# A change to a kernel

A Trainium2 kernel in raw Bass. Each change is traced through the code before it is run; then its result is given, and at the end why.

## The inputs

From the reference program:

~~~python
kernel_name = 'mk_rec_standalone_d1_rec_r8_f6c60e'
_drawn_inputs = setup_inputs
def setup_inputs(seed: int=0):
    np.random.seed(seed)
    _w = jnp.asarray
    def _rec_inputs():
        import jax
        import jax.numpy as jnp
        _rk = jax.random.key(seed)
        r_x = -0.000520686 + 1.00062 * jax.random.normal(jax.random.fold_in(_rk, 1), (512, 32, 32), jnp.float32)
        return r_x
    r_x = _rec_inputs()
    def _L0_rec_setup():
        import jax, jax.numpy as jnp
        import numpy as np
        def _cin(x, Ws, bs):
            B, F, D = x.shape
            h = x
            directs = []
            n_layers = len(Ws)
            for i, (W, b) in enumerate(zip(Ws, bs)):
                O = W.shape[0]
                H = h.shape[1]
                z = jnp.einsum('bhd,bmd,ohm->bod', h, x, W.reshape(O, H, F))
                z = jax.nn.relu(z + b[None, :, None])
                if i < n_layers - 1:
                    half = O // 2
                    h, direct = (z[:, :half, :], z[:, half:, :])
                else:
                    direct = z
                directs.append(direct)
            out = jnp.concatenate(directs, axis=1)
            return jnp.sum(out, axis=-1)
        key = jax.random.key(seed)
        ks = jax.random.split(key, 4)
        B, F, D = (256, 32, 32)
        x = jax.random.normal(ks[0], (B, F, D), dtype=jnp.float32)
        W0 = jax.random.normal(ks[1], (128, 32 * F), dtype=jnp.float32) * 0.05
        W1 = jax.random.normal(ks[2], (128, 64 * F), dtype=jnp.float32) * 0.05
        W2 = jax.random.normal(ks[3], (1, 64 * F), dtype=jnp.float32) * 0.05
        return {'x': x, 'W0': W0, 'b0': jnp.zeros((128,), jnp.float32), 'W1': W1, 'b1': jnp.zeros((128,), jnp.float32), 'W2': W2, 'b2': jnp.zeros((1,), jnp.float32)}
    _L0_rec_all = _L0_rec_setup()
    _L0_rec_in = {k: v for k, v in _L0_rec_all.items() if k in ('W0', 'b0', 'W1', 'b1', 'W2', 'b2')}
    del _L0_rec_all
    return {'r_x': r_x, 'L0_rec_W0': _L0_rec_in['W0'], 'L0_rec_b0': _L0_rec_in['b0'], 'L0_rec_W1': _L0_rec_in['W1'], 'L0_rec_b1': _L0_rec_in['b1'], 'L0_rec_W2': _L0_rec_in['W2'], 'L0_rec_b2': _L0_rec_in['b2']}
def setup_inputs(seed=0):
    import zlib
    import numpy as np
    out = dict(_drawn_inputs(seed))
    spreads = {'L0_rec_b0': (0.0, 0.1), 'L0_rec_b1': (0.0, 0.1)}
    factors = {}
    for name, (base, spread) in spreads.items():
        noise = np.random.default_rng([zlib.crc32(name.encode()), seed]).standard_normal(out[name].shape)
        drawn = base * np.exp(spread * noise) if base else spread * noise
        out[name] = jnp.asarray(drawn.astype(out[name].dtype))
    for name, factor in factors.items():
        out[name] = (out[name] * factor).astype(out[name].dtype)
    return out
~~~

## The kernel

This version passes the check below. Lines that stand in the diff are not repeated here, as marked.

~~~python
from contextlib import ExitStack
import concourse.bass as bass
from concourse import mybir
F32 = mybir.dt.float32
F32R = mybir.dt.float32r
BF16 = mybir.dt.bfloat16
ALU = mybir.AluOpType
ACT = mybir.ActivationFunctionType
AX_X = mybir.AxisListType.X
P = 128
FIELDS = 32
D = 32
CHUNK = 512
PAIR = 2 * CHUNK
HALF = 64
T0 = 5
T1 = 16
SLOTS = T0 + T1
SYM_ROWS = 16 * FIELDS + FIELDS // 2
# ... lines 20 to 26 stand in the diff
LAYER2_TILE = 5
# ... lines 28 to 35 stand in the diff
    def __init__(self, i, k, last=False):
        first = T0 if last else 0
        self.k, self.i = k, i
        self.layer1 = k >= T0
        self.pair = i if self.layer1 else i + 1
        self.tile = k - T0 if self.layer1 else k
        self.before = T0 + SLOTS * i + (k - first)
        self.done = self.before + 1
        self.ring = (T0 + (SLOTS * i if last else 0) + k - first) % RING
        if self.layer1 and self.tile < 2:
            self.spread_free = None if isinstance(i, int) and i == 0 else self.before - 1 - (T0 - first)
        else:
            self.spread_free = self.before - 1
        self.on_vector = k in LO_ON_VECTOR
        self.stacked = k == STACKED
        self.lo = (count_lo(T0 - 1, self.on_vector) + count_lo(SLOTS - 1, self.on_vector) * i
                   + count_lo(k, self.on_vector, first))
class FirstSlot(Slot):
    def __init__(self, k):
        self.k, self.layer1, self.pair, self.tile = k, False, 0, k
        self.before, self.done = k, k + 1
        self.ring = k % RING
        self.on_vector = k in LO_ON_VECTOR
        self.stacked = k == STACKED
        self.lo = count_lo(k, self.on_vector)
def cin_kernel(nc, x, x_wrapped, x_cols, w0_straight, w0_mirrored, b0, w1, b1, w2, b2, sel, ident, pick_b, out):
    n_cols = x.shape[1]
# ... lines 63 to 69 stand in the diff
            return ctx.enter_context(nc.sbuf_tensor(name, shape, dt))
        def psum(name, shape):
            return ctx.enter_context(nc.psum_tensor(name, shape, F32))
        def sem(name):
            return ctx.enter_context(nc.semaphore(name))
        w0a = sb("w0a", [P, T0, P])
        w0b = sb("w0b", [P, T0, P])
        w1s = sb("w1s", [P, T1, P])
        w0_hi = sb("w0_hi", [P, T0, P], F32R)
        w0_lo = sb("w0_lo", [P, STACKED, P], F32R)
        w1_hi = sb("w1_hi", [P, T1, P], F32R)
        w1_lo = sb("w1_lo", [P, T1, P], F32R)
        w2s = sb("w2s", [HALF, FIELDS])
        b0s = sb("b0s", [P, 1])
        b1s = sb("b1s", [P, 1])
        b2s = sb("b2s", [P, 1])
# ... lines 86 to 93 stand in the diff
        xt = sb("xt", [P, n_cols // P * FIELDS])
        prod = sb("prod", [P, RING, PAIR])
        hi = sb("hi", [P, RING, PAIR], F32R)
        lo = sb("lo", [P, RING, PAIR], F32R)
        h1 = sb("h1", [P, PAIR])
        h2 = sb("h2", [HALF, PAIR])
        direct = sb("direct", [P, PAIR])
        sums = sb("sums", [P, samples + B_PAIR])
        v = sb("v", [P, BLOCKS * FIELDS])
        z2_in = sb("z2_in", [P, BLOCKS * pairs])
        z2 = sb("z2", [P, BLOCKS * pairs])
        res = sb("res", [P, 4, P + 1])
        xe = psum("xe", [P, 2, 2, CHUNK])
# ... lines 107 to 121 stand in the diff
        xp_loaded = sem("xp_loaded")
        layer0_loaded = sem("layer0_loaded")
        xt_loaded = sem("xt_loaded")
        xe_ready = sem("xe_ready")
        prod_ready = sem("prod_ready")
        hi_ready = sem("hi_ready")
        lo_vector_ready = sem("lo_vector_ready")
        lo_pool_ready = sem("lo_pool_ready")
        slot_done = sem("slot_done")
        h1_ready = sem("h1_ready")
        direct0_ready = sem("direct0_ready")
        direct1_ready = sem("direct1_ready")
        h2_ready = sem("h2_ready")
        direct_summed = sem("direct_summed")
        u_ready = sem("u_ready")
        v_ready = sem("v_ready")
        z2_summed = sem("z2_summed")
        z2_ready = sem("z2_ready")
        turned = sem("turned")
        z2_final = sem("z2_final")
        res_ready = sem("res_ready")
        stored = sem("stored")
# ... lines 144 to 213 stand in the diff
                    mm = pe.matmul(xe[:, slot.tile % 2, c, :], sels[:, slot.tile, :], xp[:, c * CHUNK:(c + 1) * CHUNK],
                                   start=True, stop=True)
                mm.then_inc(xe_ready, 1)
            def contract(slot, c):
                acc = acc1 if slot.layer1 else acc0
                w_hi, w_lo, tiles = (w1_hi, w1_lo, T1) if slot.layer1 else (w0_hi, w0_lo, T0)
                cols = slice(c * CHUNK, (c + 1) * CHUNK)
                if c == 0:
                    pe.wait_ge(hi_ready, slot.done)
                    if slot.stacked:
                        pe.wait_ge(lo_vector_ready if slot.on_vector else lo_pool_ready, slot.lo)
                first, final = slot.tile == 0, slot.tile == tiles - 1
                if slot.stacked:
                    mm = pe.matmul(acc[:, c, :], w_hi[:, slot.tile, :], hi[:, slot.ring, cols], start=False, stop=True)
                    if c == 1:
                        mm.then_inc(slot_done, 1)
                    return
                pe.matmul(acc[:, c, :], w_hi[:, slot.tile, :], hi[:, slot.ring, cols], start=first, stop=False)
                pe.matmul(acc[:, c, :], w_lo[:, slot.tile, :], hi[:, slot.ring, cols], start=False, stop=False)
                if c == 0:
                    pe.wait_ge(lo_vector_ready if slot.on_vector else lo_pool_ready, slot.lo)
                mm = pe.matmul(acc[:, c, :], w_hi[:, slot.tile, :], lo[:, slot.ring, cols], start=False, stop=final)
                if c == 1:
                    mm.then_inc(slot_done, 1)
            def layer2(i, place, free):
                pe.wait_ge(prod_ready, free)
                pe.wait_ge(h2_ready, i + 1)
                for a in range(BLOCKS):
# ... lines 242 to 247 stand in the diff
                after = [] if is_last else [Slot(i + 1, k, before_last) for k in range(T0 if before_last else 0, SLOTS)]
                ahead = slots[AHEAD:] + after[:AHEAD]
                for n, slot in enumerate(slots):
                    if slot.k == 0:
                        pe.wait_ge(h1_ready, 2 * (i + 1))
                        pe.wait_ge(direct0_ready, i + 1)
# ... lines 254 to 259 stand in the diff
                        spread(ahead[n])
                    for c in range(2):
                        contract(slot, c)
                    if slot.layer1 and slot.tile == LAYER2_TILE and not is_first:
                        layer2(i - 1, (slot.tile + 1 + AHEAD) % 2, slot.done + AHEAD - 1)
            pe.wait_ge(w_hi_ready, 1)
            pe.wait_ge(w_lo_ready, 2)
            opening = [FirstSlot(k) for k in range(T0)]
# ... lines 268 to 308 stand in the diff
                if slot.layer1:
                    dve.wait_ge(xe_ready, T1 * slot.pair + slot.tile + 1)
                    spread = xe[:, slot.tile % 2, :, :].rearrange("p c n -> p (c n)")
                    dve.tensor_tensor(prod[:, slot.ring, :], spread, h1[:, :], ALU.mult).then_inc(prod_ready, 1)
                else:
                    dve.tensor_tensor(prod[:, slot.ring, :], x_shifted[:, slot.tile, :], x4[:, :],
                                      ALU.mult).then_inc(prod_ready, 1)
            def make_lo(slot):
                dve.wait_ge(hi_ready, slot.done)
                rows = slice(2 * FIELDS, 3 * FIELDS) if slot.stacked else slice(0, P)
                to = hi if slot.stacked else lo
                dve.tensor_tensor(to[rows, slot.ring, :], prod[rows, slot.ring, :], hi[rows, slot.ring, :].bitcast(F32),
                                  ALU.subtract).then_inc(lo_vector_ready, 1)
            def slots_of(slots, after):
                for n, slot in enumerate(slots):
                    multiply(slot)
                    if n >= LO_LAG and slots[n - LO_LAG].on_vector:
                        make_lo(slots[n - LO_LAG])
                    after(slot)
                for slot in slots[-LO_LAG:]:
                    if slot.on_vector:
                        make_lo(slot)
            def sum_direct(i, rows):
                dve.tensor_reduce(sums[rows, bass.ds(i * B_PAIR, B_PAIR)],
                                  direct[rows, :].rearrange("p (b d) -> p b d", d=D), AX_X, ALU.add).then_inc(direct_summed, 1)
            def layer2(i, place):
                dve.wait_ge(u_ready, i + 1)
                dve.tensor_tensor(v[:, :], xe[:, place, 0, 0:BLOCKS * FIELDS],
                                  xt[:, bass.ds(i * (BLOCKS * FIELDS), BLOCKS * FIELDS)], ALU.mult).then_inc(v_ready, 1)
                dve.wait_ge(v_ready, i + 1)
                dve.tensor_reduce(z2_in[:, bass.ds(i * BLOCKS, BLOCKS)], v[:, :].rearrange("p (a m) -> p a m", m=FIELDS),
                                  AX_X, ALU.add).then_inc(z2_summed, 1)
            def body(i, is_first=False, is_last=False):
# ... lines 342 to 349 stand in the diff
                            dve.wait_ge(direct1_ready, i)
                        sum_direct(i, slice(0, HALF) if is_first else slice(0, P))
                        if not is_first:
                            layer2(i - 1, (slot.tile + 1) % 2)
                if is_last:
                    dve.wait_ge(h1_ready, 2 * (i + 1))
# ... lines 356 to 367 stand in the diff
                body(i)
            body(last, is_last=True)
# ... lines 370 to 379 stand in the diff
        def _(pool):
            def slots_of(slots):
                for slot in slots:
                    if not slot.on_vector:
                        pool.wait_ge(hi_ready, slot.done)
# ... lines 385 to 455 stand in the diff
    import numpy as np
    import ml_dtypes
    import concourse.bacc as bacc
    from concourse.bass_utils import run_bass_kernel_spmd
    samples, fields, d = r_x.shape
    x = np.ascontiguousarray(np.asarray(r_x).transpose(1, 0, 2)).reshape(fields, samples * d)
    x_cols = np.ascontiguousarray(x.reshape(fields, -1, P).transpose(2, 1, 0)).reshape(P, -1)
    w0 = np.asarray(L0_rec_W0).reshape(P, fields, fields)
    straight = np.zeros((P, T0, P), w0.dtype)
    mirrored = np.zeros((P, T0, P), w0.dtype)
    for s in range(17):
        m = np.arange(fields if s < 16 else fields // 2)
        for copy in range(3 if s == 16 else 1):
            rows = (s % 4 + copy) * fields + m
            straight[rows, s // 4] = w0[:, m, (m + s) % fields].T
            if s:
                mirrored[rows, s // 4] = w0[:, (m + s) % fields, m].T
    w1 = np.asarray(L0_rec_W1).reshape(P, HALF, T1, 2).transpose(3, 1, 2, 0)
    w1 = np.ascontiguousarray(w1).reshape(P, T1, P)
    sel = np.zeros((PARTS, fields, T1, P), np.float32)
    for t in range(T1):
        for half in range(2):
            sel[:, 2 * t + half, t, half * HALF:(half + 1) * HALF] = 1
    sel = sel.reshape(PARTS * fields, T1, P).astype(ml_dtypes.bfloat16)
    ident = np.eye(P, dtype=np.float32)
    pick_b = np.repeat(np.eye(4, dtype=np.float32), d, axis=0)
    arrays = {
        "x": x, "x_wrapped": np.concatenate([x, x[:fields // 2]]), "x_cols": x_cols, "w0_straight": straight, "w0_mirrored": mirrored,
        "b0": np.asarray(L0_rec_b0).reshape(P, 1), "w1": w1, "b1": np.asarray(L0_rec_b1).reshape(P, 1),
        "w2": np.asarray(L0_rec_W2), "b2": np.ascontiguousarray(np.broadcast_to(np.asarray(L0_rec_b2).reshape(1, 1), (P, 1))),
        "sel": sel, "ident": ident, "pick_b": pick_b,
    }
    nc = bacc.Bacc("TRN2", target_bir_lowering=False, num_devices=1)
    ins = {n: nc.dram_tensor(f"in_{n}", v.shape, mybir.dt.from_np(v.dtype), kind="ExternalInput").ap()
           for n, v in arrays.items()}
    out = nc.dram_tensor("out_0", (samples, P + 1), F32, kind="ExternalOutput").ap()
    cin_kernel(nc, *ins.values(), out)
    r = run_bass_kernel_spmd(nc, [{f"in_{n}": v for n, v in arrays.items()}], core_ids=[0])
    return r.results[0]["out_0"]
~~~

## The check

Each version is built for the chip and then run in the instruction-level simulator with its race detector on. The run must end, and the outputs must be finite and agree with the reference within bounds. A version can fail by a data race, a semaphore race, a deadlock, NaN or inf, wrong values, a read of memory that it has not written, or a refusal by the build. The simulator fills memory that was never written with NaN and refuses most reads of bytes that still belong to an earlier tile. The race detector takes semaphore waits and drains, with what follows from them, as order. Queue order serves between TensorE's matmuls and transposes, except in the row-tile case below; on another engine it does not order a compute instruction's write after an earlier compute instruction's read, whatever the distance. It also counts as data races, when nothing orders them, two engines on one PSUM bank and 32-partition quadrant, reads included; two matmuls from different row tiles of one tiling mode into one bank and quadrant; and two Pool instructions in which different Q7 cores both read or both write the same 16 partitions, the cores being counted from each operand's start partition. A wait on an engine's compute instruction covers its earlier compute instructions. Most reads of SBUF or PSUM bytes last written under another tensor's name are refused, padding included.

## Change 1, to the kernel above

~~~diff
--- before.py
+++ after.py
@@ -20,7 +20,6 @@
 PARTS = 3
 RING = 7
 AHEAD = 4
-GROUP = 4
 LO_ON_VECTOR = (1, 4, 7, 9, 14, 16, 19)
 LO_LAG = 2
 B_PAIR = PAIR // D
@@ -28,8 +27,10 @@
 BLOCKS = PAIR // P
 Q = PAIR // 4
 STACKED = T0 - 1
-PARTS_AT = {T0 + 5 * g + 2 * step: (step, g + 1) for g in range(3) for step in range(PARTS)}
-CUTS = {T0 + 5 * g + 2 * step + 1: (step, g + 1) for g in range(3) for step in range(PARTS - 1)}
+ROUND_AT = {6: 0, 9: 1, 12: 2}
+REST_AT = {7: 0, 10: 1}
+DIRECT0_AT = 18
+H2_AT, DIRECT1_AT = 3, 4
 def count_lo(k, on_vector, first=0):
     return sum((s in LO_ON_VECTOR) == on_vector for s in range(first, k + 1))
 class Slot:
@@ -63,7 +64,6 @@
     pairs = n_cols // PAIR
     last = pairs - 1
     q_cols = n_cols // 4
-    group_cols = GROUP * Q
     samples = n_cols // D
     with ExitStack() as ctx:
         def sb(name, shape, dt=F32):
@@ -86,8 +86,9 @@
         sels = sb("sels", [PARTS * FIELDS, T1, P], BF16)
         idents = sb("idents", [P, P])
         pick_bs = sb("pick_bs", [P, 4])
-        xq = sb("xq", [P, 2, group_cols])
-        xq_parts = sb("xq_parts", [P, PARTS, group_cols], BF16)
+        xq = sb("xq", [P, Q])
+        xq_parts = sb("xq_parts", [P, PARTS, Q], BF16)
+        x_rest = sb("x_rest", [PARTS * FIELDS, PAIR])
         xp = sb("xp", [PARTS * FIELDS, PAIR], BF16)
         x4 = sb("x4", [P, PAIR])
         x_shifted = sb("x_shifted", [P, T0, PAIR])
@@ -107,15 +108,17 @@
         acc0 = psum("acc0", [P, 2, CHUNK])
         acc1 = psum("acc1", [P, 2, CHUNK])
         parts_dram = nc.dram_tensor("parts_scratch", (P, PARTS, q_cols), BF16, kind="Internal").ap()
-        x_shifted_zeroed = sem("x_shifted_zeroed")
         w0_loaded = sem("w0_loaded")
         w1_loaded = sem("w1_loaded")
         small_loaded = sem("small_loaded")
+        sel_loaded = sem("sel_loaded")
         final_loaded = sem("final_loaded")
         w0_summed = sem("w0_summed")
         w_hi_ready = sem("w_hi_ready")
         w_lo_ready = sem("w_lo_ready")
-        xq_loaded = [sem(f"xq_loaded{place}") for place in range(2)]
+        first_part_ready = sem("first_part_ready")
+        first_rest_ready = sem("first_rest_ready")
+        xq_loaded = sem("xq_loaded")
         part_ready = sem("part_ready")
         rest_ready = sem("rest_ready")
         parts_stored = sem("parts_stored")
@@ -144,70 +147,58 @@
         block = ctx.enter_context(nc.Block())
         x_q = x.rearrange("m (q j i) -> j m q i", j=4, i=Q)
         parts_q = parts_dram.rearrange("(j m) r n -> r m j n", j=4)
-        n_groups = pairs // GROUP
-        layer0_dmas = 4 + 4 + 3
+        layer0_dmas = 1 + 4 + 1
+        x4_source = bass.AP(x.tensor, 0, [[0, 4], [n_cols, FIELDS], [1, n_cols]])
+        last_source = bass.AP(x_wrapped.tensor, FIELDS // 2 * n_cols, [[0, 4], [n_cols, FIELDS], [1, n_cols]])
         @block.sync
         def _(sp):
-            def load_xq(g):
-                if g >= 2:
-                    sp.wait_ge(part_ready, PARTS * (g - 1))
-                for j in range(4):
-                    sp.dma_start(xq[j * FIELDS:(j + 1) * FIELDS, g % 2, :].rearrange("p (q i) -> p q i", i=Q),
-                                 x_q[j][:, g * GROUP:(g + 1) * GROUP, :]).then_inc(xq_loaded[g % 2], 16)
+            def load_xq(q):
+                sp.dma_start(xq[:, :], x_q[:, :, bass.ds(q, 1), :]).then_inc(xq_loaded, 16)
             def load_parts(q):
+                sp.wait_ge(parts_stored, 16 * q)
+                sp.wait_ge(xe_ready, T1 * q)
                 for r in range(PARTS):
                     sp.dma_start(xp[r * FIELDS:(r + 1) * FIELDS, :].rearrange("p (j i) -> p j i", i=Q),
                                  parts_q[r][:, :, bass.ds(q * Q, Q)]).then_inc(xp_loaded, 16)
             def load_layer0(q):
                 cols = bass.ds(q * PAIR, PAIR)
+                sp.dma_start(x4[:, :], x4_source[:, :, cols]).then_inc(layer0_loaded, 16)
                 for j in range(4):
                     rows = slice(j * FIELDS, (j + 1) * FIELDS)
-                    sp.dma_start(x4[rows, :], x[:, cols]).then_inc(layer0_loaded, 16)
                     for_tiles = bass.AP(x_wrapped.tensor, j * n_cols, [[n_cols, FIELDS], [4 * n_cols, STACKED], [1, n_cols]])
                     sp.dma_start(x_shifted[rows, 0:STACKED, :], for_tiles[:, :, cols]).then_inc(layer0_loaded, 16)
-                    if j < 3:
-                        rest = slice(j * FIELDS, j * FIELDS + FIELDS // 2)
-                        sp.dma_start(x_shifted[rest, STACKED, :], x[FIELDS // 2:, cols]).then_inc(layer0_loaded, 16)
-            sp.wait_ge(x_shifted_zeroed, 1)
+                sp.dma_start(x_shifted[:, STACKED, :], last_source[:, :, cols]).then_inc(layer0_loaded, 16)
+            def refill(q):
+                sp.wait_ge(prod_ready, T0 + SLOTS * (q - 2) + T0)
+                load_layer0(q)
+                sp.wait_ge(part_ready, PARTS * (q - 1))
+                load_xq(q)
+                load_parts(q - 1)
             load_layer0(0)
-            sp.dma_start(w0a[:, :, :], w0_straight).then_inc(w0_loaded, 16)
-            sp.dma_start(w0b[:, :, :], w0_mirrored).then_inc(w0_loaded, 16)
-            load_xq(0)
-            sp.dma_start(w1s[:, :, :], w1).then_inc(w1_loaded, 16)
-            sp.dma_start(b0s[:, :], b0).then_inc(small_loaded, 16)
+            load_xq(1)
             sp.dma_start(b1s[:, :], b1).then_inc(small_loaded, 16)
             sp.dma_start(w2s[:, :], w2.rearrange("a (h m) -> (a h) m", m=FIELDS)).then_inc(small_loaded, 16)
             sp.dma_start(b2s[:, :], b2).then_inc(small_loaded, 16)
-            sp.dma_start(sels[:, :, :], sel).then_inc(small_loaded, 16)
-            sp.wait_ge(parts_stored, 16)
-            load_parts(0)
             sp.wait_ge(prod_ready, T0)
+            sp.wait_ge(first_rest_ready, 1)
             load_layer0(1)
-            load_xq(1)
-            load_xq(2)
             sp.dma_start(xt[:, :], x_cols).then_inc(xt_loaded, 16)
             sp.dma_start(idents[:, :], ident).then_inc(final_loaded, 16)
             sp.dma_start(pick_bs[:, :], pick_b).then_inc(final_loaded, 16)
-            load_xq(3)
-            def refill(q):
-                sp.wait_ge(prod_ready, T0 + SLOTS * (q - 2) + T0)
-                load_layer0(q)
-                sp.wait_ge(xe_ready, T1 * (q - 1))
-                load_parts(q - 1)
-            refill(2)
-            sp.wait_ge(parts_stored, 16 * n_groups)
-            with sp.Fori(3, pairs) as q:
+            with sp.Fori(2, pairs) as q:
                 refill(q)
-            sp.wait_ge(xe_ready, T1 * last)
             load_parts(last)
-            sp.wait_ge(res_ready, 9)
+            sp.wait_ge(res_ready, 3)
             sp.dma_start(out.rearrange("(q r) c -> q r c", r=4), res[:, :, :]).then_inc(stored, 16)
             sp.wait_ge(stored, 16)
         @block.tensor
         def _(pe):
             def spread(slot):
                 if slot.tile == 0:
-                    pe.wait_ge(xp_loaded, 16 * PARTS * (slot.pair + 1))
+                    if isinstance(slot.pair, int) and slot.pair == 0:
+                        pe.wait_ge(first_part_ready, 4)
+                    else:
+                        pe.wait_ge(xp_loaded, 16 * PARTS * slot.pair)
                 if slot.spread_free is not None:
                     pe.wait_ge(prod_ready, slot.spread_free)
                 for c in range(2):
@@ -242,6 +233,14 @@
                     mm = pe.matmul(xe[:, place, 0, a * FIELDS:(a + 1) * FIELDS], h2[:, a * P:(a + 1) * P], w2s[:, :],
                                    start=True, stop=True)
                 mm.then_inc(u_ready, 1)
+            def turn(half, summed):
+                pe.wait_ge(direct_summed, summed)
+                rows = slice(half * HALF, (half + 1) * HALF)
+                for r in range(4):
+                    start = half * B_PAIR + r
+                    mm = pe.transpose((acc0, acc1)[half][:, 0, r * HALF:(r + 1) * HALF],
+                                      sums[rows, start:start + samples - 3:4], idents[rows, rows])
+                mm.then_inc(turned, 1)
             def body(i, is_first=False, is_last=False, before_last=False):
                 first_k = T0 if is_last else 0
                 slots = [Slot(i, k, is_last) for k in range(first_k, SLOTS)]
@@ -254,6 +253,8 @@
                     if slot.k == T0 and not is_first:
                         pe.wait_ge(direct1_ready, i)
                         pe.wait_ge(h2_ready, i)
+                    if is_last and slot.k == SLOTS - 1:
+                        turn(0, pairs)
                     if n < len(ahead) and ahead[n].layer1:
                         if slot.layer1 and slot.tile == LAYER2_TILE + 1 and not is_first:
                             pe.wait_ge(v_ready, i)
@@ -268,41 +269,24 @@
             for slot in opening:
                 for c in range(2):
                     contract(slot, c)
-            pe.wait_ge(w_hi_ready, 2)
-            pe.wait_ge(w_lo_ready, 3)
-            pe.wait_ge(small_loaded, 16 * 5)
+            pe.wait_ge(w_hi_ready, 3)
+            pe.wait_ge(w_lo_ready, 4)
+            pe.wait_ge(sel_loaded, 16)
             body(0, is_first=True)
             with pe.Fori(1, last - 1) as i:
                 body(i)
             body(last - 1, before_last=True)
+            pe.wait_ge(final_loaded, 32)
             body(last, is_last=True)
             layer2(last, 0, T0 + SLOTS * last + T1)
-            pe.wait_ge(final_loaded, 32)
-            pe.wait_ge(direct_summed, pairs + 1)
-            for r in range(4):
-                if r >= 2:
-                    pe.wait_ge(res_ready, 2 * (r - 1))
-                for half in range(2):
-                    rows = slice(half * HALF, (half + 1) * HALF)
-                    start = half * B_PAIR + r
-                    mm = pe.transpose((acc0, acc1)[half][:, r % 2, 0:HALF],
-                                      sums[rows, start:start + samples - 3:4], idents[rows, rows])
-                mm.then_inc(turned, 1)
+            turn(1, pairs + 1)
             pe.wait_ge(z2_ready, 1)
             pe.matmul(xe[:, 1, 0, 0:4], z2[:, :], pick_bs[:, :], start=True, stop=True).then_inc(z2_final, 1)
         @block.vector
         def _(dve):
-            dve.memset(x_shifted[:, STACKED, :], 0.0).then_inc(x_shifted_zeroed, 1)
-            def cut(step, g):
-                dve.wait_ge(part_ready, PARTS * g + step + 1)
-                dve.tensor_tensor(xq[:, g % 2, :], xq[:, g % 2, :], xq_parts[:, step, :], ALU.subtract).then_inc(rest_ready, 1)
-            dve.wait_ge(w0_loaded, 32)
-            dve.tensor_tensor(w0a[:, :, :], w0a[:, :, :], w0b[:, :, :], ALU.add).then_inc(w0_summed, 1)
-            dve.wait_ge(w_hi_ready, 1)
-            dve.tensor_tensor(w0_lo[:, :, :], w0a[:, 0:STACKED, :], w0_hi[:, 0:STACKED, :].bitcast(F32), ALU.subtract).then_inc(w_lo_ready, 1)
-            mid = slice(FIELDS, 2 * FIELDS)
-            dve.tensor_tensor(w0_hi[mid, STACKED, :], w0a[mid, STACKED, :], w0_hi[mid, STACKED, :].bitcast(F32),
-                              ALU.subtract).then_inc(w_lo_ready, 1)
+            def take_off(step, q):
+                dve.wait_ge(part_ready, PARTS * (q - 1) + step + 1)
+                dve.tensor_tensor(xq[:, :], xq[:, :], xq_parts[:, step, :], ALU.subtract).then_inc(rest_ready, 1)
             def multiply(slot):
                 if not isinstance(slot.done, int) or slot.done > RING:
                     dve.wait_ge(slot_done, slot.done - RING)
@@ -342,8 +326,8 @@
                 def after(slot):
                     if slot.k == T0 - 1:
                         dve.wait_ge(h1_ready, 2 * (i + 1))
-                    if is_first and slot.k in CUTS:
-                        cut(*CUTS[slot.k])
+                    if not is_last and slot.k in REST_AT:
+                        take_off(REST_AT[slot.k], i + 1)
                     if slot.layer1 and slot.tile == LAYER2_TILE + AHEAD:
                         dve.wait_ge(direct0_ready, i + 1)
                         if not is_first:
@@ -356,12 +340,25 @@
                 else:
                     dve.wait_ge(layer0_loaded, 16 * layer0_dmas * (i + 2))
                 slots_of([Slot(i, k, is_last) for k in range(T0 if is_last else 0, SLOTS)], after)
+            def after_first(slot):
+                if slot.k == 1:
+                    dve.wait_ge(w0_loaded, 32)
+                    dve.tensor_tensor(w0a[:, :, :], w0a[:, :, :], w0b[:, :, :], ALU.add).then_inc(w0_summed, 1)
+                if slot.k == 2:
+                    dve.wait_ge(first_part_ready, 1)
+                    dve.tensor_tensor(x_rest[:, :], x4[0:PARTS * FIELDS, :], xp[:, :], ALU.subtract).then_inc(first_rest_ready, 1)
+                if slot.k == 3:
+                    dve.wait_ge(w_hi_ready, 1)
+                    dve.tensor_tensor(w0_lo[:, :, :], w0a[:, 0:STACKED, :], w0_hi[:, 0:STACKED, :].bitcast(F32),
+                                      ALU.subtract).then_inc(w_lo_ready, 1)
+                    mid = slice(FIELDS, 2 * FIELDS)
+                    dve.tensor_tensor(w0_hi[mid, STACKED, :], w0a[mid, STACKED, :], w0_hi[mid, STACKED, :].bitcast(F32),
+                                      ALU.subtract).then_inc(w_lo_ready, 1)
             dve.wait_ge(layer0_loaded, 16 * layer0_dmas)
-            slots_of([FirstSlot(k) for k in range(T0)], lambda slot: None)
-            cut(0, 0)
-            dve.wait_ge(w_hi_ready, 2)
-            dve.tensor_tensor(w1_lo[:, :, :], w1s[:, :, :], w1_hi[:, :, :].bitcast(F32), ALU.subtract).then_inc(w_lo_ready, 1)
-            cut(1, 0)
+            slots_of([FirstSlot(k) for k in range(T0)], after_first)
+            third = slice(2 * FIELDS, 3 * FIELDS)
+            dve.wait_ge(first_part_ready, 2)
+            dve.tensor_tensor(x_rest[third, :], x_rest[third, :], xp[third, :], ALU.subtract).then_inc(first_rest_ready, 1)
             body(0, is_first=True)
             dve.wait_ge(xt_loaded, 16)
             with dve.Fori(1, last) as i:
@@ -370,10 +367,8 @@
             dve.wait_ge(direct1_ready, pairs)
             sum_direct(pairs, slice(HALF, P))
             layer2(last, 0)
-            for r in range(4):
-                dve.wait_ge(turned, r + 1)
-                for half, acc in enumerate((acc0, acc1)):
-                    dve.tensor_copy(res[:, r, half * HALF:(half + 1) * HALF], acc[:, r % 2, 0:HALF]).then_inc(res_ready, 1)
+            dve.wait_ge(turned, 2)
+            dve.tensor_copy(res[:, :, HALF:P], acc1[:, 0, 0:4 * HALF].rearrange("p (r a) -> p r a", a=HALF)).then_inc(res_ready, 1)
             dve.wait_ge(z2_final, 1)
             dve.tensor_copy(res[:, :, P:P + 1], xe[:, 1, 0, 0:4].rearrange("p (r a) -> p r a", a=1)).then_inc(res_ready, 1)
         @block.gpsimd
@@ -385,71 +380,106 @@
                         pool.tensor_tensor(lo[:, slot.ring, :], prod[:, slot.ring, :], hi[:, slot.ring, :].bitcast(F32),
                                            ALU.subtract).then_inc(lo_pool_ready, 1)
             slots_of([FirstSlot(k) for k in range(T0)])
+            for half in range(2):
+                tiles = slice(half * T1 // 2, (half + 1) * T1 // 2)
+                pool.wait_ge(w_hi_ready, 2 + half)
+                pool.tensor_tensor(w1_lo[:, tiles, :], w1s[:, tiles, :], w1_hi[:, tiles, :].bitcast(F32),
+                                   ALU.subtract).then_inc(w_lo_ready, 1)
             with pool.Fori(0, last) as i:
                 slots_of([Slot(i, k) for k in range(SLOTS)])
             slots_of([Slot(last, k, True) for k in range(T0, SLOTS)])
         @block.scalar
         def _(act):
-            def part(step, g):
+            act.dma_start(w0a[:, :, :], w0_straight).then_inc(w0_loaded, 16)
+            act.dma_start(w0b[:, :, :], w0_mirrored).then_inc(w0_loaded, 16)
+            act.dma_start(sels[:, :, :], sel).then_inc(sel_loaded, 16)
+            act.dma_start(w1s[:, :, :], w1).then_inc(w1_loaded, 16)
+            act.dma_start(b0s[:, :], b0).then_inc(small_loaded, 16)
+            def part(step, q):
                 if step:
-                    act.wait_ge(rest_ready, step + 2 * g)
+                    act.wait_ge(rest_ready, 2 * (q - 1) + step)
                 else:
-                    act.wait_ge(xq_loaded[g % 2], 64 * (g // 2 + 1))
-                    if g:
-                        act.wait_ge(parts_stored, 16 * g)
-                act.activation(xq_parts[:, step, :], xq[:, g % 2, :], ACT.Copy).then_inc(part_ready, 1)
-            def store_parts(g):
-                act.wait_ge(part_ready, PARTS * (g + 1))
-                act.dma_start(parts_dram[:, :, g * group_cols:(g + 1) * group_cols], xq_parts[:, :, :]).then_inc(parts_stored, 16)
-            act.wait_ge(w0_summed, 1)
-            act.activation(w0_hi[:, :, :], w0a[:, :, :], ACT.Copy).then_inc(w_hi_ready, 1)
+                    act.wait_ge(xq_loaded, 16 * q)
+                    if not isinstance(q, int) or q > 1:
+                        act.wait_ge(parts_stored, 16 * (q - 1))
+                act.activation(xq_parts[:, step, :], xq[:, :], ACT.Copy).then_inc(part_ready, 1)
+            def store_parts(q):
+                act.wait_ge(part_ready, PARTS * q)
+                act.dma_start(parts_dram[:, :, bass.ds(q * Q, Q)], xq_parts[:, :, :]).then_inc(parts_stored, 16)
             def make_hi(slot):
                 act.wait_ge(prod_ready, slot.done)
                 act.activation(hi[:, slot.ring, :], prod[:, slot.ring, :], ACT.Copy).then_inc(hi_ready, 1)
-            def leave_layer0(i, done, is_first=False):
+            def leave_hidden0(i, half, is_first=False):
+                if half == 0:
+                    act.wait_ge(slot_done, T0 + SLOTS * i)
+                    if not is_first:
+                        act.wait_ge(prod_ready, T0 + SLOTS * i)
+                act.activation(h1[half * HALF:(half + 1) * HALF, :], acc0[0:HALF, :, :].rearrange("p c n -> p (c n)"),
+                               ACT.Relu, bias=b0s[0:HALF, :]).then_inc(h1_ready, 1)
+            def leave_direct0(i, done):
                 act.wait_ge(slot_done, done)
-                if not is_first:
-                    act.wait_ge(prod_ready, T0 + SLOTS * i)
-                for half in range(2):
-                    act.activation(h1[half * HALF:(half + 1) * HALF, :],
-                                   acc0[0:HALF, :, :].rearrange("p c n -> p (c n)"), ACT.Relu,
-                                   bias=b0s[0:HALF, :]).then_inc(h1_ready, 1)
-                if not is_first:
+                if not isinstance(i, int) or i > 0:
                     act.wait_ge(direct_summed, i)
                 act.activation(direct[0:HALF, :], acc0[HALF:P, :, :].rearrange("p c n -> p (c n)"), ACT.Relu,
                                bias=b0s[HALF:P, :]).then_inc(direct0_ready, 1)
-            def leave_layer1(i, done):
+            def leave_hidden1(i, done):
                 act.wait_ge(slot_done, done)
-                act.wait_ge(direct_summed, i + 1)
                 act.activation(h2[:, :], acc1[0:HALF, :, :].rearrange("p c n -> p (c n)"), ACT.Relu,
                                bias=b1s[0:HALF, :]).then_inc(h2_ready, 1)
+            def leave_direct1(i):
+                act.wait_ge(direct_summed, i + 1)
                 act.activation(direct[HALF:P, :], acc1[HALF:P, :, :].rearrange("p c n -> p (c n)"), ACT.Relu,
                                bias=b1s[HALF:P, :]).then_inc(direct1_ready, 1)
             def body(i, is_first=False, is_last=False):
-                leave_layer0(i, T0 if is_first else T0 + SLOTS * (i - 1) + T0, is_first)
-                for slot in [Slot(i, k, is_last) for k in range(T0 if is_last else 0, SLOTS)]:
+                first_k = T0 if is_last else 0
+                if is_first or is_last:
+                    leave_hidden0(i, 0, is_first)
+                    leave_hidden0(i, 1, is_first)
+                for slot in [Slot(i, k, is_last) for k in range(first_k, SLOTS)]:
                     make_hi(slot)
-                    if not is_first and slot.k == (T0 if is_last else T0 - 2):
-                        leave_layer1(i - 1, T0 + SLOTS * i)
-                    if is_first and slot.k - 1 in PARTS_AT and PARTS_AT[slot.k - 1][0] == PARTS - 1:
-                        store_parts(PARTS_AT[slot.k - 1][1])
-                    if is_first and slot.k in PARTS_AT:
-                        part(*PARTS_AT[slot.k])
-            for k in range(T0):
-                make_hi(FirstSlot(k))
-                if k == 1:
-                    part(0, 0)
+                    if not (is_first or is_last) and slot.k < 2:
+                        leave_hidden0(i, slot.k)
+                    if not is_first and slot.k == first_k + H2_AT:
+                        leave_hidden1(i - 1, T0 + SLOTS * i)
+                    if not is_first and slot.k == first_k + DIRECT1_AT:
+                        leave_direct1(i - 1)
+                    if not is_last:
+                        if slot.k in ROUND_AT:
+                            part(ROUND_AT[slot.k], i + 1)
+                            if ROUND_AT[slot.k] == PARTS - 1:
+                                store_parts(i + 1)
+                        if slot.k == DIRECT0_AT:
+                            leave_direct0(i + 1, T0 + SLOTS * i + T0)
+            second, third = slice(FIELDS, 2 * FIELDS), slice(2 * FIELDS, PARTS * FIELDS)
+            act.wait_ge(layer0_loaded, 16 * layer0_dmas)
+            act.activation(xp[:, :], x4[0:PARTS * FIELDS, :], ACT.Copy).then_inc(first_part_ready, 1)
+            make_hi(FirstSlot(0))
+            act.wait_ge(w0_summed, 1)
+            act.activation(w0_hi[:, :, :], w0a[:, :, :], ACT.Copy).then_inc(w_hi_ready, 1)
+            make_hi(FirstSlot(1))
+            make_hi(FirstSlot(2))
+            act.wait_ge(first_rest_ready, 1)
+            act.activation(xp[third, :], x_rest[third, :], ACT.Copy).then_inc(first_part_ready, 1)
+            make_hi(FirstSlot(3))
+            act.activation(xp[second, :], x_rest[second, :], ACT.Copy).then_inc(first_part_ready, 1)
+            make_hi(FirstSlot(4))
+            act.wait_ge(first_rest_ready, 2)
+            act.activation(xp[third, :], x_rest[third, :], ACT.Copy).then_inc(first_part_ready, 1)
             act.wait_ge(w1_loaded, 16)
-            act.activation(w1_hi[:, :, :], w1s[:, :, :], ACT.Copy).then_inc(w_hi_ready, 1)
-            part(1, 0)
-            part(2, 0)
-            store_parts(0)
-            act.wait_ge(small_loaded, 16 * 5)
+            for half in range(2):
+                tiles = slice(half * T1 // 2, (half + 1) * T1 // 2)
+                act.activation(w1_hi[:, tiles, :], w1s[:, tiles, :], ACT.Copy).then_inc(w_hi_ready, 1)
+            act.wait_ge(small_loaded, 16 * 4)
+            leave_direct0(0, T0)
             body(0, is_first=True)
             with act.Fori(1, last) as i:
                 body(i)
             body(last, is_last=True)
-            leave_layer1(last, T0 + SLOTS * last + T1)
+            act.wait_ge(turned, 1)
+            act.activation(res[:, :, 0:HALF], acc0[:, 0, 0:4 * HALF].rearrange("p (r a) -> p r a", a=HALF),
+                           ACT.Copy).then_inc(res_ready, 1)
+            leave_hidden1(last, T0 + SLOTS * last + T1)
+            leave_direct1(last)
             act.wait_ge(z2_summed, pairs)
             act.activation(z2[:, :], z2_in[:, :], ACT.Relu, bias=b2s[:, :]).then_inc(z2_ready, 1)
 def kernel(r_x, L0_rec_W0, L0_rec_b0, L0_rec_W1, L0_rec_b1, L0_rec_W2, L0_rec_b2):
~~~

### Trace

1. The diff, hunk by hunk.
   - Constants: `GROUP`, `PARTS_AT` and `CUTS` go; `ROUND_AT`, `REST_AT`, `DIRECT0_AT = 18` and `H2_AT, DIRECT1_AT = 3, 4` come.
   - Buffers: `xq` becomes [128,256], `xq_parts` [128,3,256]; `x_rest` [96,1024] is new.
   - Semaphores: `sel_loaded`, `first_part_ready`, `first_rest_ready` and a single `xq_loaded` come; `x_shifted_zeroed` goes.
   - Sync: `layer0_dmas` 6, broadcast sources for `x4` and tile 4, one `refill` loop from 2, `res_ready` 3.
   - TensorE: pair 0's spread waits on `first_part_ready`; `turn` writes `acc0`/`acc1`.
   - VectorE: `take_off` replaces `cut`; `after_first` holds the weight work; one final copy from `acc1`.
   - Pool: it now makes `w1_lo` in two halves.
   - ScalarE: it issues weight DMAs, makes the first `xp`, and splits the old layer exits into `leave_hidden0`, `leave_direct0`, `leave_hidden1` and `leave_direct1` at chosen slots.

2. Numbers: `n_cols` 16384, `pairs` 16, `last` 15, `Q` 256, `B_PAIR` 32, `SLOTS` 21. The `xq` buffers shrink by more than `x_rest` adds (4 KiB per partition), so space is no concern.

3. Does tile 4 change value, now that all 128 rows hold x instead of zeros? `last_source` reads wrapped rows 16..47, within 48. Weight rows 16..31 of each 32-row copy, and all of rows 96..127, stay zero in `straight` and `mirrored`. Finite x times zero adds nothing.

4. Layer-0 loads: 1+4+1 DMAs give 96 per pair. Load 1 waits `prod_ready` 5 and `first_rest_ready` 1. The latter follows VectorE's read of `x4` and, through `first_part_ready` 1, ScalarE's read. Load q waits `T0 + SLOTS * (q - 2) + T0`, so q=2 waits 10, after pair 1's five products; q=15 waits 283. No overwrite precedes its reader.

5. First `xp`: ScalarE writes 96 rows (1), VectorE forms `x_rest` (rest 1), ScalarE writes the third rows (2) and second rows (3), VectorE subtracts the third rows after 2 (rest 2), ScalarE writes them again (4). PE waits 4. Every in-place step has the other engine's wait between. `load_parts(1)` waits `xe_ready` 16, behind PE's reads.

6. `w_lo_ready` now has two incrementing engines. Could Pool meet PE's wait for 2? Pool first waits `w_hi_ready` 2, which ScalarE posts after `make_hi(FirstSlot(4))`, hence after `prod_ready` 5. VectorE issues that product after both `w_lo` subtracts in `after_first(3)`, and a wait on it covers them. The counts 1 and 2 belong to VectorE; closed.

7. Parts stream: `load_xq(q)` waits `part_ready` 3(q-1); `part(0,q)` waits `xq_loaded` 16q and `parts_stored` 16(q-1); `rest_ready` runs 2(q-1)+step. For q=1: 16, none, 1, 2. For q=15: 240, 224, 29, 30. Each matches its producer, and stores 1..15 cover each `load_parts(1..15)`. `small_loaded` 64 is b0, b1, w2 and b2; PE's `w2s` read follows it through `h2_ready`.

8. Middle trip, i=5. PE's slot 0 waits `h1_ready` 12. ScalarE posts these after `make_hi` for k=0 and k=1, which are layer 0 and need no spread. PE waits `h2_ready` 5 and `direct1_ready` 5 at k=5; ScalarE posts them after k=3 and k=4, again layer 0. VectorE's products for k=0..4 need `slot_done` at most two short of body 4's end plus loads. Nothing circles here.

9. Last trip, i=15, `first_k` = 5. ScalarE's positions become k=8 for `leave_hidden1(14)` and k=9 for `leave_direct1(14)`, each after `make_hi(slot)` of that same slot. Is k=9's product available without PE passing its own wait?
   - PE: `if slot.k == T0 and not is_first:` then `pe.wait_ge(direct1_ready, i)`. In this body that is n=0, and the wait stands before `spread(ahead[n])`.
   - Spread ahead: body 14 has `ahead = slots[AHEAD:] + after[:AHEAD]`, whose last four entries (n=17..20) are the last body's k=5,6,7,8, tiles 0..3. k=9, tile 4, is `ahead[0]` of the last body, spread only after the wait.
   - Count: pairs 0..14 give `xe_ready` 240; four tiles more make 244.

10. VectorE at k=9 waits `xe_ready, T1 * slot.pair + slot.tile + 1` = 240+4+1 = 245. It stays at 244, so `prod_ready` stops at 324. `done` for k=9 is 5+315+4+1 = 325, and ScalarE's `make_hi` waits for 325. Thus `leave_direct1(14)` is never reached and `direct1_ready` stays at 14, while PE waits for 15. PE waits on ScalarE, ScalarE on VectorE, VectorE on PE.

11. Could another path post these counts? `layer2` increments `u_ready`, not `xe_ready`; the sixteenth `direct1_ready` comes after the body; and the fifteenth is posted only by this call. The earlier arrangement left layer 1 after `make_hi` of k=5, whose tile had been spread ahead; k=9 is the first slot outside the four-tile lead. The cycle is independent of timing.

12. `turn(0, pairs)`, briefly: `direct_summed` 16 follows VectorE's `h1_ready` 32 and `direct0_ready` 16, so both ScalarE reads of `acc0` are over; the output is 4×64 = 256 columns in one bank. It would be sound but is not reached.

13. Weighing: the new DMA sources spell their shapes with more dimensions than their destinations; the Trainium skill does not say how a builder treats that, so it carries only a small chance of refusal. No race was found in the hand-offs. The three-engine cycle at the opening of body 15 is certain on every schedule, so the forecast is a hang late in the run.

Verdict before the run: it deadlocks (chance of passing: 4 in 100).

### Result

The version deadlocked.

~~~text
DeadlockException: Deadlock detected!
simulate(): machine quiescent with 48 timeline(s) still parked — deadlock:
  core 0 I-144: parked on SemWait { wait: SyncWait { sync_type: semaphore, id: 134, ant_name: Some("res_ready"), wait_mode: sem_ge_imm, wait_value: Some(3), wait_reg: None }, receive_overhead_ns: 0 }
  core 0 I-1488: parked on SemWait { wait: SyncWait { sync_type: semaphore, id: 123, ant_name: Some("h1_ready"), wait_mode: sem_ge_imm, wait_value: Some(32), wait_reg: None }, receive_overhead_ns: 11 }
  core 0 I-1640: parked on SemWait { wait: SyncWait { sync_type: semaphore, id: 119, ant_name: Some("hi_ready"), wait_mode: sem_ge_imm, wait_value: Some(321), wait_reg: None }, receive_overhead_ns: 35 }
  core 0 I-1883: parked on SemWait { wait: SyncWait { sync_type: semaphore, id: 122, ant_name: Some("slot_done"), wait_mode: sem_ge_imm, wait_value: Some(320), wait_reg: None }, receive_overhead_ns: 4 }
[cut]
~~~

## Trying a fix

The cut message parks VectorE at `h1_ready` 32, entering body 15, and ScalarE at `slot_done` 320; `hi_ready` 321 is likely Pool's wait for k=5. `leave_hidden0(15, 0)` asks `T0 + SLOTS * i` = 320, all of body 14. But at n=19 PE spreads the last body's k=7: `spread_free` = 322-1 = 321, the product of k=5, which needs `h1_ready` 32. So slot 319 is never contracted. `acc0` was complete at 5+294+5 = 304, the count `leave_layer0` used; restore it for every pair but the first. Behind this stands the cycle of steps 9 and 10: `direct1_ready` 15 follows `make_hi` of k=9, yet PE waits for it before spreading k=9. Only k=5 to 8 are spread ahead, so both layer-1 exits must come by offset 3.

~~~diff
--- before.py
+++ after.py
@@ -31,5 +31,5 @@
 REST_AT = {7: 0, 10: 1}
 DIRECT0_AT = 18
-H2_AT, DIRECT1_AT = 3, 4
+H2_AT, DIRECT1_AT = 2, 3
 def count_lo(k, on_vector, first=0):
     return sum((s in LO_ON_VECTOR) == on_vector for s in range(first, k + 1))
@@ -412,5 +412,5 @@
             def leave_hidden0(i, half, is_first=False):
                 if half == 0:
-                    act.wait_ge(slot_done, T0 + SLOTS * i)
+                    act.wait_ge(slot_done, T0 if is_first else T0 + SLOTS * (i - 1) + T0)
                     if not is_first:
                         act.wait_ge(prod_ready, T0 + SLOTS * i)
~~~

With 304 ScalarE can post `h1_ready` 32 once `prod_ready` reaches 320, so products 321 and 322 free PE's spreads of k=7 and k=8. ScalarE then reaches k=8 (product 324, ring wait 317) and posts `direct1_ready` 15 without needing any work that stands behind PE's wait for it. `h2` and `acc1` keep their own wait on slot 320. In middle trips the exits fall after k=2 and k=3, still layer 0. The unrun tail, `turn` and the result copies, is the remaining risk. Chance of passing: 88 in 100.

The patched version passed the check.

The passing run bears out both hunks together; neither ran alone, and the patched version was not run on a chip. The patch cures: `leave_hidden0` still waits for the final `acc0`. It moves both layer-1 exits one slot earlier in every trip, where only the last needed `DIRECT1_AT` earlier and `H2_AT` could have stayed; a condition on `is_last` in ScalarE's `body` would also do. The owner of `hi_ready` 321 was a guess. TensorE's own parked wait is cut from the message; it is read from the code.

## Why change 1 failed

The rule comes from the code: an exit may await no contraction or product that stands behind a spread or a wait that needs this exit's output. Middle bodies escape because their last four lookahead slots are layer 0, which is not spread. Before the change `leave_layer0` and `leave_layer1` both kept it, the latter after k=5. The second cycle breaks the same rule. The waits form a ring independent of timing, so a chip would hang too.

The trace in hindsight. The outcome came by a wrong cause: steps 9 and 10 decided it with a later cycle, and the wait for `slot_done` 320 was never tested.

Step 9, "four tiles more make 244": only tiles 0 and 1 are spread, giving 242; tile 2 needs `prod_ready` 321.

Step 10, "It stays at 244" and "`prod_ready` stops at 324": 242 and 320. Its "PE waits for 15" is not reached either; TensorE is held in body 14. The ring that closed has other waits: TensorE on VectorE's product, VectorE on ScalarE's `h1_ready`, and ScalarE on TensorE's `slot_done`.

Step 13, "at the opening of body 15": the hang is at n=19 of body 14.

By the code the `direct1_ready` cycle would hold once the first is gone (not run); the patched version lacks it, posting after k=8, the last tile spread ahead. Step 13's doubt about source shapes is settled: the build ran.

To carry over. When a change moves a stage's exit or adds a completion wait to it, compare all that the exit awaits, both the count and the slots whose work precedes it in its own queue, with the earliest point where the awaited engine, its lookahead included, needs that stage's output. Do so for the loop and for each peeled trip. Start in the trip before the last, since the first cycle met hides later ones.
